# A change to a kernel

A Trainium2 kernel in raw Bass. Each change is traced through the code before it is run; then its result is given, and at the end why.

## The inputs

From the reference program:

~~~python
kernel_name = 'mk_cond_seq_d4_seqx_r4_36b2bd'
~~~

The reference program's inputs, by name, type and shape:

~~~text
x: float32 [64, 64, 256]
cond_256: float32 [64, 64]
L0_cond_norm_w: float32 [256, 64]
L0_cond_up_w: float32 [2048, 256]
L0_cond_down_w: float32 [256, 1024]
L1_cond_attn_gamma_w: float32 [256, 64]
L1_cond_attn_beta_w: float32 [256, 64]
L1_cond_W_q: float32 [256, 256]
L1_cond_W_k: float32 [256, 256]
L1_cond_W_v: float32 [256, 256]
L1_cond_W_o: float32 [256, 256]
L1_cond_attn_alpha_w: float32 [256, 64]
L1_cond_ffn_gamma_w: float32 [256, 64]
L1_cond_ffn_beta_w: float32 [256, 64]
L1_cond_gate_w: float32 [1024, 256]
L1_cond_hidden_w: float32 [1024, 256]
L1_cond_out_w: float32 [256, 1024]
L1_cond_out_b: float32 [256]
L1_cond_ffn_alpha_w: float32 [256, 64]
L2_cond_weight: float32 [256]
L2_cond_bias: float32 [256]
L2_cond_lin_w: float32 [256, 64]
L2_cond_lin_b: float32 [256]
L3_cond_Wd: float32 [128, 256]
L3_cond_bd: float32 [128]
L3_cond_Wu: float32 [256, 128]
L3_cond_bu: float32 [256]
L3_cond_Wdd: float32 [32768, 64]
L3_cond_bdd: float32 [32768]
L3_cond_Wdu: float32 [32768, 64]
L3_cond_bdu: float32 [32768]
~~~

## The kernel

This version passes the check below. Parts that the changes do not touch are left out, as marked.

~~~python
from contextlib import ExitStack
import numpy as np
import concourse.bass as bass
from concourse import mybir
F32 = mybir.dt.float32
F32R = mybir.dt.float32r
BF16 = mybir.dt.bfloat16
I32 = mybir.dt.int32
ALU = mybir.AluOpType
ACT = mybir.ActivationFunctionType
AX = mybir.AxisListType
P = 128
NB, L, D = 64, 64, 256
C = 64
FF = 1024
BN = 128
DC = D // P
FC = FF // P
TILES = NB * L // P
# ... lines 20 to 25 stand in the diff
    if isinstance(value, int) and value <= 0:
        return
    eng.wait_ge(sem, value)
def exists(index, count):
    return not isinstance(index, int) or 0 <= index < count
def at(index, size=1):
# ... lines 32 to 37 stand in the diff
    with eng.Fori(1, blocks // 2 - 1) as pair:
        for odd in range(2):
            body(pair * 2 + odd, odd)
    for n in range(blocks - 2, blocks + after):
        body(n, n % 2)
def three_pass(tensor, out, stationary, moving, start, stop):
    (s_hi, s_lo), (m_hi, m_lo) = stationary, moving
    tensor.matmul(out, s_hi, m_hi, start=start, stop=False)
    tensor.matmul(out, s_hi, m_lo, start=False, stop=False)
    return tensor.matmul(out, s_lo, m_hi, start=False, stop=stop)
def build(nc, x, cond_t, cond_w, vectors, masks, w_up, w_down, w_attn, w_ffn, w_hyper, w_base, out):
# ... lines 49 to 51 left out
    with ExitStack() as whole:
        def sem(name):
            return whole.enter_context(nc.semaphore(name))
        def sbuf(stack, name, shape, dtype=F32):
            return stack.enter_context(nc.sbuf_tensor(name, shape, dtype))
        def psum(stack, name, shape, dtype=F32):
            return stack.enter_context(nc.psum_tensor(name, shape, dtype))
        X = sbuf(whole, "X", [P, TILES, D])
        ident = sbuf(whole, "ident", [P, P])
# ... lines 61 to 63 left out
        mask = sbuf(whole, "mask", [P, 6])
        CT = sbuf(whole, "CT", [P, 8, DC, NB])
        l2_w2 = sbuf(whole, "l2_w2", [P, DC])
        sumsq = sbuf(whole, "sumsq", [P, TILES])
        rstd = sbuf(whole, "rstd", [P, TILES])
# ... lines 69 to 76 left out
        wb_hi = sbuf(whole, "wb_hi", [P, 4, 2, D], F32R)
        wb_lo = sbuf(whole, "wb_lo", [P, 4, 2, D], F32R)
        rsqrt_step = sem("rsqrt_step")
        rsqrt_count = [0]
        def rsqrt_all(dve, source, scale, eps):
            half_i, nh, y = newton[:, 0].bitcast(I32), newton[:, 1], newton[:, 2]
            t = newton[:, 0]
            def step(ins):
                rsqrt_count[0] += 1
                ins.then_inc(rsqrt_step, 1)
                dve.wait_ge(rsqrt_step, rsqrt_count[0])
# ... lines 88 to 224 left out
        with ExitStack() as s:
            xn = sbuf(s, "a_xn", [P, 4, D])
            h = sbuf(s, "a_h", [P, DC, 512])
            h_hi = sbuf(s, "a_h_hi", [P, 2, DC, 512], F32R)
            h_lo = sbuf(s, "a_h_lo", [P, 2, DC, 512], F32R)
# ... lines 230 to 243 left out
            tr_ps = psum(s, "a_tr_ps", [P, 2, 512])
# ... lines 245 to 258 left out
            with nc.Block() as block:
# ... lines 260 to 264 left out
                    def body(n, odd):
                        for t in range(4):
                            T = n * 4 + t
                            if exists(T, TILES):
                                load(T, t % 2)
                            if exists(T - 3, TILES):
                                wait(sp, hy_ev_act, T - 2)
                                wait(sp, hy_ev_dve, T - 2)
                                sp.dma_start(scratch[:, at((T - 3) * 1024, 1024)],
                                             hy_out[:, (t + 1) % 2]).then_inc(hy_st[(t + 1) % 2], 16)
# ... lines 275 to 279 left out
                    def body(n, odd):
                        for t in range(4):
                            T = n * 4 + t
                            if exists(T, TILES):
                                pool.wait_ge(hy_hi_made, T + 1)
                                wait(pool, hy_done, 2 * (T - 1))
                                pool.tensor_tensor(hy_lo[:, t % 2], hy_in[:, t % 2], hy_hi[:, t % 2].bitcast(F32),
                                                   ALU.subtract).then_inc(hy_lo_made, 1)
                            if t == 2 and exists(n + 1, BLOCKS):
                                wait(pool, hi_made, n + 2)
                                pool.tensor_tensor(h_lo[:, 1 - odd], h[:, :, :], h_hi[:, 1 - odd].bitcast(F32),
                                                   ALU.subtract).then_inc(lo_made, 1)
                    pipeline(pool, 1, BLOCKS, 0, body)
                @block.scalar
                def _(act):
                    act.activation(warm[:, :], neg_magic[:, :], ACT.Gelu)
                    def body(n, odd):
                        for t in range(4):
# ... lines 298 to 314 left out
                            if exists(T - 1, TILES):
# ... lines 316 to 319 left out
                                act.activation(hy_out[:, (t + 1) % 2, 0:512], hy_ps[:, :], ACT.Copy,
                                               scale=0.1).then_inc(hy_ev_act, 1)
# ... lines 322 to 388 left out
                def _(pe):
                    def up(T, n, odd, t, half):
                        wait(pe, prod_done, 2 * T - 1 + half)
                        if t == 0 and half == 0:
                            wait(pe, hi_made, n + 1)
                            wait(pe, lo_made, n + 1)
                        tok = slice(t * P, (t + 1) * P)
# ... lines 396 to 411 left out
                    def body(n, odd):
                        for t in range(4):
# ... lines 414 to 416 left out
                            if exists(T - 2, TILES):
                                wait(pe, qt_made, T - 1)
                                wait(pe, resid_done, T - 2)
# ... lines 420 to 423 left out
                            if t == 1 and exists(n + 1, BLOCKS):
                                wait(pe, xn_ready, n + 2)
                                for i in range(4):
                                    for c in range(DC):
                                        ins = pe.transpose(tr_ps[:, c, i * P:(i + 1) * P], xn[:, i, c * P:(c + 1) * P], ident[:, :])
                                ins.then_inc(norm_turned, 1)
# ... lines 430 to 433 left out
                            if exists(T - 1, TILES):
                                wait(pe, quant_done, T)
                                wait(pe, qt_made, T - 1)
                                wait(pe, h_made, n + (2 if t >= 1 else 1)) if not isinstance(n, int) else \
                                    wait(pe, h_made, min(BLOCKS, n + (2 if t >= 1 else 1)))
                                for f in range(FC):
                                    ins = pe.transpose(tr_ps[:, f // 4, (f % 4) * P:(f % 4 + 1) * P],
                                                       quant[:, (t + 1) % 2, f * P:(f + 1) * P], ident[:, :])
                                ins.then_inc(q_turned, 1)
                                hyper(T - 1, t + 1, 1)
                    pipeline(pe, 1, BLOCKS, 1, body)
        scope_a.close()
        if DEBUG == "A":
            return return_after_a(nc, X, out_tiles, whole)
        scope_bc = ExitStack()
        wc_hi = sbuf(scope_bc, "wc_hi", [P, 6 * FF], F32R)
        wc_lo = sbuf(scope_bc, "wc_lo", [P, 6 * FF], F32R)
        with ExitStack() as s:
            TOK = 256
            SEQ = TOK // L
            BLOCKS = NB // SEQ
            xn = sbuf(s, "b_xn", [P, 2, D])
            h = sbuf(s, "b_h", [P, DC, TOK])
            h_hi = sbuf(s, "b_h_hi", [P, 2, DC, TOK], F32R)
            h_lo = sbuf(s, "b_h_lo", [P, 2, DC, TOK], F32R)
            q_hi = sbuf(s, "b_q_hi", [P, 2, DC * SEQ, 2, L], F32R)
# ... lines 460 to 467 stand in the diff
            prob = sbuf(s, "b_prob", [P, 2, 8 * L])
            prob_t = sbuf(s, "b_prob_t", [P, 2, 4, P])
            s_max = sbuf(s, "b_s_max", [P, 2, 8])
            recip = sbuf(s, "b_recip", [P, 2, 8])
            o_norm = sbuf(s, "b_o_norm", [P, 2, 8, 16])
            o_hi = sbuf(s, "b_o_hi", [P, 2, 2, TOK], F32R)
            o_lo = sbuf(s, "b_o_lo", [P, 2, 2, TOK], F32R)
            y_t = sbuf(s, "b_y_t", [P, DC, TOK])
            sq = sbuf(s, "b_sq", [P, 2, D])
            PIECE = 6 * FF // BLOCKS
            wc_in = sbuf(s, "b_wc_in", [P, 2, PIECE])
            s_ps = [psum(s, f"b_s_ps{i}", [P, 512]) for i in range(2)]
            g_ps = [psum(s, f"b_g_ps{i}", [P, 512]) for i in range(2)]
# ... lines 481 to 494 stand in the diff
            o_turned, o_hi_made, o_lo_made = sem("b_o_turned"), sem("b_o_hi_made"), sem("b_o_lo_made")
            proj_done, yt_made, y_turned, resid_done, sq_done = (
                sem("b_proj_done"), sem("b_yt_made"), sem("b_y_turned"), sem("b_resid_done"), sem("b_sq_done"))
# ... lines 498 to 533 stand in the diff
                                               wc_hi[:, at(n * PIECE, PIECE)].bitcast(F32), ALU.subtract).then_inc(wc_made_lo, 1)
                    pipeline(pool, 2, BLOCKS, 0, body)
                @block.scalar
# ... lines 537 to 551 stand in the diff
                                wait(act, pv_done, B - 2)
                                act.activation(prob_t[:, (b + 1) % 2].rearrange("p a b -> p (a b)"), pt_ps[:, :],
                                               ACT.Identity).then_inc(pt_made, 1)
                            if exists(B, NB):
                                wait(act, shift_done, B + 1)
# ... lines 557 to 593 stand in the diff
                                    ins = act.activation(sq[:, i], X[:, at((n - 2) * 2 + i)], ACT.Square,
                                                         accum_out=sumsq[:, at((n - 2) * 2 + i)])
                                ins.then_inc(sq_done, 1)
# ... lines 597 to 710 stand in the diff
                                        ins = pe.matmul(o_ps[half * L:(half + 1) * L, i * 34:(i + 1) * 34],
                                                        prob_t[:, b % 2, i, half * L:(half + 1) * L],
                                                        v_bd[:, m_odd, (b + 2) % 4, :, :, c * 4 + half * 2 + pair].rearrange("p a b -> p (a b)"),
                                                        start=True, stop=True)
                                ins.then_inc(pv_done, 1)
                            if exists(B - 1, NB):
                                wait(pe, exp_done, B)
                                wait(pe, pt_made, B - 1)
# ... lines 719 to 768 stand in the diff
        wg = [w[:, 0:2 * FF].rearrange("p (c f) -> p c f", c=DC) for w in (wc_hi, wc_lo)]
        wh = [w[:, 2 * FF:4 * FF].rearrange("p (c f) -> p c f", c=DC) for w in (wc_hi, wc_lo)]
        wo = [w[:, 4 * FF:6 * FF].rearrange("p (f d) -> p f d", d=D) for w in (wc_hi, wc_lo)]
        with ExitStack() as s:
            TOK = 512
            SEQ = TOK // L
            BLOCKS = NB // SEQ
            STEPS = BLOCKS * FC
            xn = sbuf(s, "c_xn", [P, 4, D])
            h = sbuf(s, "c_h", [P, DC, TOK])
            h_hi = sbuf(s, "c_h_hi", [P, 2, DC, TOK], F32R)
            h_lo = sbuf(s, "c_h_lo", [P, 2, DC, TOK], F32R)
            silu = sbuf(s, "c_silu", [P, 2, TOK])
            act_f = sbuf(s, "c_act", [P, 2, TOK])
            act_hi = sbuf(s, "c_act_hi", [P, 4, TOK], F32R)
            act_lo = sbuf(s, "c_act_lo", [P, 4, TOK], F32R)
            y_t = sbuf(s, "c_y_t", [P, DC, TOK])
            u_ps = psum(s, "c_u_ps", [P, 4, 512])
            y_ps = psum(s, "c_y_ps", [P, DC, 512])
            tr_ps = psum(s, "c_tr_ps", [P, 2, 512])
            xn_ready, norm_turned, hg_made, h_made, hi_made, lo_made = (
                sem("c_xn_ready"), sem("c_norm_turned"), sem("c_hg_made"), sem("c_h_made"), sem("c_hi_made"), sem("c_lo_made"))
            up_done, silu_done, prod_done, act_hi_made, act_lo_made, down_done = (
                sem("c_up_done"), sem("c_silu_done"), sem("c_prod_done"), sem("c_act_hi_made"), sem("c_act_lo_made"), sem("c_down_done"))
            yt_made, y_turned, resid_done = sem("c_yt_made"), sem("c_y_turned"), sem("c_resid_done")
            with nc.Block() as block:
                @block.gpsimd
                def _(pool):
                    def body(n, odd):
                        if exists(n + 1, BLOCKS):
                            wait(pool, hi_made, n + 2)
                            pool.tensor_tensor(h_lo[:, 1 - odd], h[:, :, :], h_hi[:, 1 - odd].bitcast(F32),
                                               ALU.subtract).then_inc(lo_made, 1)
                    pipeline(pool, 1, BLOCKS, 0, body)
                @block.scalar
                def _(act):
                    act.activation(warm[:, :], ident[:, 0:1], ACT.Silu)
                    def body(n, odd):
                        for m in range(FC):
# ... lines 808 to 812 left out
                            if exists(M - 1, STEPS):
                                wait(act, prod_done, M)
                                wait(act, down_done, M - 4)
                                act.activation(act_hi[:, (m + 3) % 4], act_f[:, (m + 1) % 2], ACT.Identity).then_inc(act_hi_made, 1)
                            if m == 3 and exists(n + 1, BLOCKS):
                                wait(act, h_made, n + 2)
                                wait(act, up_done, FC * n)
                                wait(act, lo_made, n)
                                act.activation(h_hi[:, 1 - odd], h[:, :, :], ACT.Identity).then_inc(hi_made, 1)
                    pipeline(act, 1, BLOCKS, 1, body)
                @block.vector
                def _(dve):
                    rsqrt_all(dve, sumsq[:, :], 1.0 / D, 1e-6)
                    def body(n, odd):
                        for m in range(FC):
                            M = n * FC + m
                            if exists(M, STEPS):
# ... lines 830 to 832 left out
                                dve.tensor_tensor(act_f[:, m % 2], u_ps[:, 2 * (m % 2) + 1], silu[:, m % 2], ALU.mult).then_inc(prod_done, 1)
                            if exists(M - 1, STEPS):
                                wait(dve, act_hi_made, M)
                                dve.tensor_tensor(act_lo[:, (m + 3) % 4], act_f[:, (m + 1) % 2], act_hi[:, (m + 3) % 4].bitcast(F32),
                                                  ALU.subtract).then_inc(act_lo_made, 1)
# ... lines 838 to 843 left out
                            if m == 2 and exists(n + 1, BLOCKS):
                                wait(dve, norm_turned, n + 2)
                                wait(dve, lo_made, n + 1)
                                seqs = at((n + 1) * SEQ, SEQ)
                                h4 = h[:, :, :].rearrange("p c (b l) -> p c b l", l=L)
# ... lines 849 to 862 left out
                            if m == 4 and exists(n - 1, BLOCKS):
                                wait(dve, y_turned, n)
                                xs = X[:, at((n - 1) * 4, 4)]
# ... lines 866 to 917 left out
        with ExitStack() as s:
            TOK = 512
            SEQ = TOK // L
            BLOCKS = NB // SEQ
            xn = sbuf(s, "d_xn", [P, 4, D])
# ... lines 923 to 926 left out
            y_t = sbuf(s, "d_y_t", [P, DC, TOK])
            result = sbuf(s, "d_result", [P, 2, 4, D])
            tr_ps = psum(s, "d_tr_ps", [P, DC, 512])
# ... lines 930 to 935 left out
            xn_ready, norm_turned, xt_made, down_done, relu_done, up_done, yt_made, y_turned, res_made = (
# ... lines 937 to 941 left out
                    def body(n, odd):
                        if exists(n, BLOCKS):
                            wait(sp, down_done, n - 1)
                            for b in range(SEQ):
                                sp.dma_start(wd[:, odd, b].rearrange("p (c f) -> p c f", c=DC),
                                             scratch[at(n * SEQ + b), :].rearrange("a (c p f) -> (a p) c f", c=DC, p=P)).then_inc(w_ld[odd], 16)
                            wait(sp, up_done, n - 1)
                            sp.dma_start(wu[:, odd], scratch[at(NB + n * SEQ, SEQ), :].rearrange("b (p f) -> p b f", p=P)).then_inc(w_ld[odd], 16)
                        if exists(n - 2, BLOCKS):
                            wait(sp, res_made, n - 1)
                            sp.dma_start(out_tiles[:, at((n - 2) * 4, 4), :], result[:, odd]).then_inc(stored[odd], 16)
# ... lines 953 to 958 left out
                    def body(n, odd):
                        if exists(n, BLOCKS):
                            wait(pool, w_ld[odd], ((n - odd) // 2 + 1 if isinstance(n, int) else (n - odd) // 2 + 1) * LOADS)
                            pool.tensor_tensor(wu[:, odd], wu[:, odd], base[:, 1].unsqueeze(1).to_broadcast([P, SEQ, D]),
                                               ALU.add).then_inc(wu_made, 1)
# ... lines 964 to 966 left out
                    def body(n, odd):
                        if exists(n, BLOCKS):
                            wait(act, down_done, n + 1)
                            wait(act, up_done, n - 1)
                            act.activation(down[:, odd], dn_ps[:, :], ACT.Relu, bias=b_down).then_inc(relu_done, 1)
                        if exists(n - 1, BLOCKS):
                            wait(act, y_turned, n)
                            if exists(n - 3, BLOCKS):
                                act.wait_ge(stored[1 - odd], ((n - 1 - (1 - odd)) // 2) * 16)
                            act.activation(result[:, 1 - odd], out_ps[:, :, :].rearrange("p a (i d) -> p (a i) d", d=D),
                                           ACT.Copy).then_inc(res_made, 1)
# ... lines 978 to 1086 left out
    w_ffn = np.concatenate([chunked(i["L1_cond_gate_w"].T).reshape(P, -1), chunked(i["L1_cond_hidden_w"].T).reshape(P, -1),
                            chunked(i["L1_cond_out_w"].T).reshape(P, -1)], 1)
# ... lines 1089 to 1104 left out
~~~

## The check

Each version is built for the chip and then run in the instruction-level simulator with its race detector on. The run must end, and the outputs must be finite and agree with the reference within bounds. A version can fail by a data race, a semaphore race, a deadlock, NaN or inf, wrong values, a read of memory that it has not written, or a refusal by the build. The simulator fills memory that was never written with NaN and refuses most reads of bytes that still belong to an earlier tile.

## Change 1, to the kernel above

~~~diff
--- before.py
+++ after.py
@@ -20,6 +20,7 @@
 HYPER = BN * D
 MAGIC = 1.5 * 2.0 ** 23
 RSQRT_SEED = float(0x5F3759DF)
+RSQRT_STEPS = 4 + 3 * 3
 SCORE_SCALE = (16 / 256) ** 0.5
 C_NORM, C_AG, C_AB, C_AA, C_FG, C_FB, C_FA, C_LIN = range(8)
 def wait(eng, sem, value):
@@ -32,6 +33,8 @@
     if isinstance(index, int):
         return slice(index, index + size)
     return bass.ds(index, size)
+def of_parity(n, odd):
+    return (n - odd) // 2 + 1
 def pipeline(eng, before, blocks, after, body):
     for n in range(-before, 2):
         body(n, n % 2)
@@ -460,8 +463,8 @@
             q_lo = sbuf(s, "b_q_lo", [P, 2, DC * SEQ, 2, L], F32R)
             k_hi = sbuf(s, "b_k_hi", [P, DC * SEQ, L], F32R)
             k_lo = sbuf(s, "b_k_lo", [P, DC * SEQ, L], F32R)
-            km_hi = sbuf(s, "b_km_hi", [P, 2, DC * SEQ, 4, L], F32R)
-            km_lo = sbuf(s, "b_km_lo", [P, 2, DC * SEQ, 4, L], F32R)
+            km_hi = sbuf(s, "b_km_hi", [P, 2, 4, DC * SEQ, L], F32R)
+            km_lo = sbuf(s, "b_km_lo", [P, 2, 4, DC * SEQ, L], F32R)
             v_raw = sbuf(s, "b_v_raw", [P, 2, D])
             v_bd = sbuf(s, "b_v_bd", [P, 2, SEQ, 2, 17, 8])
             shifted = sbuf(s, "b_shifted", [P, 2, 8, L])
@@ -481,14 +484,15 @@
             pt_ps = psum(s, "b_pt_ps", [P, 512])
             o_ps = psum(s, "b_o_ps", [P, 512])
             tr_ps = psum(s, "b_tr_ps", [P, 512])
-            y_ps = psum(s, "b_y_ps", [P, 512])
+            ot_ps = psum(s, "b_ot_ps", [P, 512])
             O_SUMS = slice(0, 4 * 34)
-            O_TURN = slice(256, 384)
             xn_ready, norm_turned, hg_made, h_made, hi_made, lo_made = (
                 sem("b_xn_ready"), sem("b_norm_turned"), sem("b_hg_made"), sem("b_h_made"), sem("b_hi_made"), sem("b_lo_made"))
             q_done, k_done, v_done = sem("b_q_done"), sem("b_k_done"), sem("b_v_done")
             q_hi_made, q_lo_made, k_hi_made, k_lo_made = sem("b_q_hi_made"), sem("b_q_lo_made"), sem("b_k_hi_made"), sem("b_k_lo_made")
-            km_hi_made, km_lo_made, v_made = sem("b_km_hi_made"), sem("b_km_lo_made"), sem("b_v_made")
+            v_made = sem("b_v_made")
+            km_in = [sem(f"b_km_in{i}") for i in range(2)]
+            KM = 16 * 16
             score_done, max_done, shift_done, exp_done = sem("b_score_done"), sem("b_max_done"), sem("b_shift_done"), sem("b_exp_done")
             p_turned, pt_made, pv_done, recip_done, on_made = (
                 sem("b_p_turned"), sem("b_pt_made"), sem("b_pv_done"), sem("b_recip_done"), sem("b_on_made"))
@@ -498,36 +502,51 @@
             v_init, wc_made_hi, wc_made_lo = sem("b_v_init"), sem("b_wc_hi"), sem("b_wc_lo")
             wc_ld = [sem(f"b_wc_ld{i}") for i in range(2)]
             v_in = [sem(f"b_v_in{i}") for i in range(2)]
+            VM = 8 * 16
             with nc.Block() as block:
                 @block.sync
                 def _(sp):
-                    sp.wait_ge(v_init, 3)
-                    def body(n, odd):
+                    sp.wait_ge(v_init, 5)
+                    def body(n, odd):
+                        nxt = 1 - odd
                         if exists(n, BLOCKS):
                             wait(sp, wc_made_lo, n - 1)
                             sp.dma_start(wc_in[:, odd], w_ffn[:, at(n * PIECE, PIECE)]).then_inc(wc_ld[odd], 16)
                         if exists(n + 1, BLOCKS):
+                            wait(sp, score_done, 4 * n)
+                            for part, made, masked in ((k_hi, k_hi_made, km_hi), (k_lo, k_lo_made, km_lo)):
+                                wait(sp, made, n + 2)
+                                for j in range(4):
+                                    for half in range(2):
+                                        rows = slice(half * L + 16 * j, half * L + 16 * (j + 1))
+                                        sp.dma_start(masked[rows, nxt, j].rearrange("p a b -> p (a b)").bitcast(F32),
+                                                     part[rows, :, :].rearrange("p a b -> p (a b)").bitcast(F32)).then_inc(km_in[nxt], 16)
                             wait(sp, pv_done, 4 * n)
-                            for two in range(2):
-                                wait(sp, v_made, 2 * n + 3 + two)
-                                for i in range(2):
-                                    for j in range(2):
-                                        sp.dma_start(v_bd[j * L:(j + 1) * L, 1 - odd, 2 * two + i, j, 0:16].rearrange("p a b -> p (a b)"),
-                                                     v_raw[i * L:(i + 1) * L, two, j * P:(j + 1) * P]).then_inc(v_in[two], 16)
+                            wait(sp, v_made, n + 2)
+                            for i in range(SEQ):
+                                for j in range(2):
+                                    sp.dma_start(v_bd[j * L:(j + 1) * L, nxt, i, j, 0:16].rearrange("p a b -> p (a b)"),
+                                                 v_raw[(i % 2) * L:(i % 2 + 1) * L, i // 2, j * P:(j + 1) * P]).then_inc(v_in[nxt], 16)
                     pipeline(sp, 1, BLOCKS, 0, body)
                 @block.gpsimd
                 def _(pool):
                     pool.memset(v_bd[:, :, :, :, :, :].rearrange("p a b c d e -> p (a b c d e)"), 0.0).then_inc(v_init, 1)
+                    for masked in (km_hi, km_lo):
+                        pool.memset(masked[:, :, :, :, :].rearrange("p a b c d -> p (a b c d)").bitcast(F32), 0.0).then_inc(v_init, 1)
                     pool.wait_ge(v_init, 1)
                     for j in range(2):
                         pool.memset(v_bd[j * L:(j + 1) * L, :, :, j, 16].rearrange("p a b c -> p (a b) c"), 1.0).then_inc(v_init, 1)
-                    pool.wait_ge(v_init, 3)
-                    def body(n, odd):
-                        for b in range(SEQ):
-                            if b == 3 and exists(n + 2, BLOCKS):
-                                wait(pool, hi_made, n + 3)
-                                pool.tensor_tensor(h_lo[:, odd], h[:, :, :], h_hi[:, odd].bitcast(F32),
-                                                   ALU.subtract).then_inc(lo_made, 1)
+                    pool.wait_ge(v_init, 5)
+                    def body(n, odd):
+                        if exists(n + 2, BLOCKS):
+                            seqs = at((n + 2) * SEQ, SEQ)
+                            h4 = h[:, :, :].rearrange("p c (b l) -> p c b l", l=L)
+                            wait(pool, hg_made, n + 3)
+                            pool.tensor_tensor(h4, h4, CT[:, C_AB, :, seqs].unsqueeze(3).to_broadcast([P, DC, SEQ, L]),
+                                               ALU.add).then_inc(h_made, 1)
+                            wait(pool, hi_made, n + 3)
+                            pool.tensor_tensor(h_lo[:, odd], h[:, :, :], h_hi[:, odd].bitcast(F32),
+                                               ALU.subtract).then_inc(lo_made, 1)
                         if exists(n, BLOCKS):
                             wait(pool, wc_made_hi, n + 1)
                             pool.tensor_tensor(wc_lo[:, at(n * PIECE, PIECE)], wc_in[:, odd],
@@ -537,15 +556,14 @@
                 def _(act):
                     act.activation(warm[:, :], ident[:, 0:1], ACT.Exp)
                     def body(n, odd):
+                        nxt = 1 - odd
                         for b in range(SEQ):
                             B = n * SEQ + b
-                            if exists(B - 3, NB):
-                                m_odd = odd if b == 3 else 1 - odd
-                                col = slice(((b + 1) % 4) * L, ((b + 1) % 4) * L + L)
-                                wait(act, o_turned, B - 2)
-                                if b == 3:
-                                    wait(act, proj_done, n - 1)
-                                act.activation(o_hi[:, m_odd, :, col], o_ps[:, O_TURN].rearrange("p (a l) -> p a l", l=L),
+                            if exists(B - 4, NB):
+                                wait(act, o_turned, B - 3)
+                                if b == 0:
+                                    wait(act, proj_done, n - 2)
+                                act.activation(o_hi[:, nxt, :, b * L:(b + 1) * L], ot_ps[:, 0:P].rearrange("p (a l) -> p a l", l=L),
                                                ACT.Identity).then_inc(o_hi_made, 1)
                             if exists(B - 1, NB):
                                 wait(act, p_turned, B)
@@ -557,37 +575,38 @@
                                 wait(act, p_turned, B - 1)
                                 act.activation(prob[:, b % 2], shifted[:, b % 2].rearrange("p a b -> p (a b)"),
                                                ACT.Exp).then_inc(exp_done, 1)
+                            if b == 0 and exists(n + 2, BLOCKS):
+                                wait(act, norm_turned, n + 2)
+                                if isinstance(n, int) and n == -2:
+                                    act.wait_ge(rsqrt_step, 2 * RSQRT_STEPS)
+                                for i in range(2):
+                                    tile = (n + 2) * 2 + i
+                                    ins = act.activation(xn[:, i:i + 1], X[:, at(tile)], ACT.Identity, scale=rstd[:, at(tile)])
+                                ins.then_inc(xn_ready, 1)
                             if b == 0 and exists(n + 1, BLOCKS):
+                                wait(act, k_done, n + 2)
+                                wait(act, km_in[odd], of_parity(n, odd) * KM)
+                                act.activation(k_hi[:, :, :].rearrange("p a b -> p (a b)"), g_ps[1][:, :], ACT.Identity).then_inc(k_hi_made, 1)
+                            if b == 1 and exists(n + 1, BLOCKS):
                                 wait(act, q_done, n + 2)
                                 wait(act, score_done, 4 * n)
                                 for half in range(2):
-                                    ins = act.activation(q_hi[:, 1 - odd, :, half], g_ps[0][:, :].rearrange("p (a t) -> p a t", t=L),
+                                    ins = act.activation(q_hi[:, nxt, :, half], g_ps[0][:, :].rearrange("p (a t) -> p a t", t=L),
                                                          ACT.Identity, scale=mask[:, 4 + half:5 + half])
                                 ins.then_inc(q_hi_made, 1)
-                            if b == 1 and exists(n + 1, BLOCKS):
-                                wait(act, k_done, n + 2)
-                                wait(act, km_hi_made, n + 1)
-                                wait(act, km_lo_made, n + 1)
-                                act.activation(k_hi[:, :, :].rearrange("p a b -> p (a b)"), g_ps[1][:, :], ACT.Identity).then_inc(k_hi_made, 1)
-                                wait(act, k_hi_made, n + 2)
-                                wait(act, score_done, 4 * n)
-                                for j in range(4):
-                                    ins = act.activation(km_hi[:, 1 - odd, :, j], k_hi[:, :, :].bitcast(F32), ACT.Identity,
-                                                         scale=mask[:, j:j + 1])
-                                ins.then_inc(km_hi_made, 1)
-                            if b >= 2 and exists(n + 1, BLOCKS):
-                                wait(act, v_done, 2 * n + b + 1)
-                                wait(act, v_in[b % 2], 64 * (n + 1))
-                                act.activation(v_raw[:, b % 2], g_ps[b % 2][:, 0:D], ACT.Identity).then_inc(v_made, 1)
-                            if b == 3 and exists(n + 2, BLOCKS):
+                            if b == 2 and exists(n + 2, BLOCKS):
                                 wait(act, h_made, n + 3)
-                                wait(act, v_done, 2 * n + 2)
+                                wait(act, v_done, n + 1)
                                 wait(act, lo_made, n + 1)
                                 act.activation(h_hi[:, odd], h[:, :, :], ACT.Identity).then_inc(hi_made, 1)
-                            if b == 1 and exists(n, BLOCKS):
+                            if b == 2 and exists(n + 1, BLOCKS):
+                                wait(act, v_done, n + 2)
+                                wait(act, v_in[odd], of_parity(n, odd) * VM)
+                                act.activation(v_raw[:, :, :].rearrange("p a b -> p (a b)"), g_ps[1][:, :], ACT.Identity).then_inc(v_made, 1)
+                            if b == 3 and exists(n, BLOCKS):
                                 wait(act, wc_ld[odd], ((n - odd) // 2 + 1) * 16)
                                 act.activation(wc_hi[:, at(n * PIECE, PIECE)], wc_in[:, odd], ACT.Identity).then_inc(wc_made_hi, 1)
-                            if b == 2 and exists(n - 2, BLOCKS):
+                            if b == 3 and exists(n - 2, BLOCKS):
                                 wait(act, resid_done, n - 1)
                                 wait(act, sq_done, n - 2)
                                 for i in range(2):
@@ -597,114 +616,95 @@
                     pipeline(act, 2, BLOCKS, 2, body)
                 @block.vector
                 def _(dve):
-                    rsqrt_all(dve, sumsq[:, :], 1.0 / D, 1e-6)
-                    def body(n, odd):
+                    def body(n, odd):
+                        nxt = 1 - odd
                         for b in range(SEQ):
                             B = n * SEQ + b
-                            if exists(B - 3, NB):
-                                m_odd = odd if b == 3 else 1 - odd
-                                col = slice(((b + 1) % 4) * L, ((b + 1) % 4) * L + L)
-                                wait(dve, o_hi_made, B - 2)
-                                dve.tensor_tensor(o_lo[:, m_odd, :, col], o_ps[:, O_TURN].rearrange("p (a l) -> p a l", l=L),
-                                                  o_hi[:, m_odd, :, col].bitcast(F32), ALU.subtract).then_inc(o_lo_made, 1)
+                            if b == 3 and exists(n - 2, BLOCKS):
+                                wait(dve, y_turned, n - 1)
+                                xs = X[:, at((n - 2) * 2, 2)]
+                                dve.tensor_tensor(xs, tr_ps[:, :].rearrange("p (i d) -> p i d", d=D), xs, ALU.add).then_inc(resid_done, 1)
                             if exists(B, NB):
+                                wait(dve, shift_done, B)
                                 wait(dve, score_done, B + 1)
                                 scores = s_ps[b % 2][:, :].rearrange("p (a l) -> p a l", l=L)
-                                wait(dve, shift_done, B)
                                 dve.tensor_reduce(s_max[:, b % 2], scores, AX.X, ALU.max).then_inc(max_done, 1)
+                            if exists(B - 4, NB):
+                                wait(dve, o_hi_made, B - 3)
+                                dve.tensor_tensor(o_lo[:, nxt, :, b * L:(b + 1) * L], ot_ps[:, 0:P].rearrange("p (a l) -> p a l", l=L),
+                                                  o_hi[:, nxt, :, b * L:(b + 1) * L].bitcast(F32), ALU.subtract).then_inc(o_lo_made, 1)
+                            if exists(B, NB):
+                                wait(dve, exp_done, B - 1)
                                 wait(dve, max_done, B + 1)
-                                wait(dve, exp_done, B - 1)
                                 dve.tensor_tensor(shifted[:, b % 2], scores, s_max[:, b % 2].unsqueeze(2).to_broadcast([P, 8, L]),
                                                   ALU.subtract).then_inc(shift_done, 1)
+                            sums = o_ps[:, O_SUMS].rearrange("p (a f) -> p a f", f=17)
                             if exists(B - 2, NB):
+                                wait(dve, on_made, B - 2)
                                 wait(dve, pv_done, B - 1)
-                                sums = o_ps[:, O_SUMS].rearrange("p (a f) -> p a f", f=17)
-                                wait(dve, on_made, B - 2)
                                 dve.reciprocal(recip[:, b % 2], sums[:, :, 16]).then_inc(recip_done, 1)
+                            if b == 0 and exists(n - 2, BLOCKS):
+                                wait(dve, proj_done, n - 1)
+                                wait(dve, y_turned, n - 2)
+                                dve.tensor_tensor(y_t[:, :, :].rearrange("p c (b l) -> p c b l", l=L),
+                                                  tr_ps[:, :].rearrange("p (c b l) -> p c b l", c=DC, l=L),
+                                                  CT[:, C_AA, :, at((n - 2) * SEQ, SEQ)].unsqueeze(3).to_broadcast([P, DC, SEQ, L]),
+                                                  ALU.mult).then_inc(yt_made, 1)
+                            if b == 1 and exists(n + 2, BLOCKS):
+                                wait(dve, norm_turned, n + 3)
+                                wait(dve, lo_made, n + 2)
+                                dve.tensor_tensor(h[:, :, :].rearrange("p c (b l) -> p c b l", l=L),
+                                                  tr_ps[:, :].rearrange("p (c b l) -> p c b l", c=DC, l=L),
+                                                  CT[:, C_AG, :, at((n + 2) * SEQ, SEQ)].unsqueeze(3).to_broadcast([P, DC, SEQ, L]),
+                                                  ALU.mult).then_inc(hg_made, 1)
+                            if exists(B - 2, NB):
+                                wait(dve, o_turned, B - 3)
                                 wait(dve, recip_done, B - 1)
-                                wait(dve, o_turned, B - 3)
                                 dve.tensor_tensor(o_norm[:, b % 2], sums[:, :, 0:16],
                                                   recip[:, b % 2].unsqueeze(2).to_broadcast([P, 8, 16]), ALU.mult).then_inc(on_made, 1)
-                            if b == 0 and exists(n + 2, BLOCKS):
-                                wait(dve, norm_turned, n + 2)
-                                for i in range(2):
-                                    tile = (n + 2) * 2 + i
-                                    ins = dve.tensor_scalar(xn[:, i], X[:, at(tile)], rstd[:, at(tile)], None, ALU.mult)
-                                ins.then_inc(xn_ready, 1)
-                            if b == 0 and exists(n + 1, BLOCKS):
+                            if b == 1 and exists(n + 1, BLOCKS):
+                                wait(dve, k_hi_made, n + 2)
+                                wait(dve, km_in[odd], of_parity(n, odd) * KM)
+                                dve.tensor_tensor(k_lo[:, :, :].rearrange("p a b -> p (a b)"), g_ps[1][:, :],
+                                                  k_hi[:, :, :].rearrange("p a b -> p (a b)").bitcast(F32), ALU.subtract).then_inc(k_lo_made, 1)
+                            if b == 2 and exists(n + 1, BLOCKS):
                                 wait(dve, q_hi_made, n + 2)
                                 for half in range(2):
-                                    ins = dve.scalar_tensor_tensor(out=q_lo[:, 1 - odd, :, half], in0=g_ps[0][:, :].rearrange("p (a t) -> p a t", t=L),
-                                                                   scalar=mask[:, 4 + half:5 + half], in1=q_hi[:, 1 - odd, :, half].bitcast(F32),
+                                    ins = dve.scalar_tensor_tensor(out=q_lo[:, nxt, :, half], in0=g_ps[0][:, :].rearrange("p (a t) -> p a t", t=L),
+                                                                   scalar=mask[:, 4 + half:5 + half], in1=q_hi[:, nxt, :, half].bitcast(F32),
                                                                    op0=ALU.mult, op1=ALU.subtract)
                                 ins.then_inc(q_lo_made, 1)
-                            if b == 1 and exists(n + 1, BLOCKS):
-                                wait(dve, k_hi_made, n + 2)
-                                wait(dve, km_lo_made, n + 1)
-                                dve.tensor_tensor(k_lo[:, :, :].rearrange("p a b -> p (a b)"), g_ps[1][:, :],
-                                                  k_hi[:, :, :].rearrange("p a b -> p (a b)").bitcast(F32), ALU.subtract).then_inc(k_lo_made, 1)
-                                wait(dve, k_lo_made, n + 2)
-                                for j in range(4):
-                                    ins = dve.tensor_scalar(km_lo[:, 1 - odd, :, j], k_lo[:, :, :].bitcast(F32),
-                                                            mask[:, j:j + 1], None, ALU.mult)
-                                ins.then_inc(km_lo_made, 1)
-                            if b == 2 and exists(n + 2, BLOCKS):
-                                wait(dve, norm_turned, n + 3)
-                                wait(dve, lo_made, n + 2)
-                                h4 = h[:, :, :].rearrange("p c (b l) -> p c b l", l=L)
-                                seqs = at((n + 2) * SEQ, SEQ)
-                                dve.tensor_tensor(h4, tr_ps[:, :].rearrange("p (c b l) -> p c b l", c=DC, l=L),
-                                                  CT[:, C_AG, :, seqs].unsqueeze(3).to_broadcast([P, DC, SEQ, L]), ALU.mult).then_inc(hg_made, 1)
-                                wait(dve, hg_made, n + 3)
-                                dve.tensor_tensor(h4, h4, CT[:, C_AB, :, seqs].unsqueeze(3).to_broadcast([P, DC, SEQ, L]),
-                                                  ALU.add).then_inc(h_made, 1)
-                            if b == 2 and exists(n - 1, BLOCKS):
-                                wait(dve, proj_done, n)
-                                wait(dve, y_turned, n - 1)
-                                dve.tensor_tensor(y_t[:, :, :].rearrange("p c (b l) -> p c b l", l=L),
-                                                  y_ps[:, :].rearrange("p (c b l) -> p c b l", c=DC, l=L),
-                                                  CT[:, C_AA, :, at((n - 1) * SEQ, SEQ)].unsqueeze(3).to_broadcast([P, DC, SEQ, L]),
-                                                  ALU.mult).then_inc(yt_made, 1)
-                            if b == 3 and exists(n - 1, BLOCKS):
-                                wait(dve, y_turned, n)
-                                xs = X[:, at((n - 1) * 2, 2)]
-                                dve.tensor_tensor(xs, tr_ps[:, :].rearrange("p (i d) -> p i d", d=D), xs, ALU.add).then_inc(resid_done, 1)
-                    pipeline(dve, 2, BLOCKS, 1, body)
+                    rsqrt_all(dve, sumsq[:, :], 1.0 / D, 1e-6)
+                    pipeline(dve, 2, BLOCKS, 2, body)
                 @block.tensor
                 def _(pe):
-                    def project(n, odd, which):
+                    def project(n, odd, which, bank):
                         for o in range(DC):
                             for c in range(DC):
-                                ins = three_pass(pe, g_ps[which][:, o * TOK:(o + 1) * TOK],
+                                ins = three_pass(pe, g_ps[bank][:, o * TOK:(o + 1) * TOK],
                                                  (wb_hi[:, which, c, o * P:(o + 1) * P], wb_lo[:, which, c, o * P:(o + 1) * P]),
                                                  (h_hi[:, odd, c], h_lo[:, odd, c]), c == 0, c == DC - 1)
                         return ins
-                    def values(odd, bank, first):
-                        for c in range(DC):
-                            tok = slice(first * L, (first + 2) * L)
-                            ins = three_pass(pe, g_ps[bank][:, 0:D], (h_hi[:, odd, c, tok], h_lo[:, odd, c, tok]),
-                                             (wb_hi[:, 2, c], wb_lo[:, 2, c]), c == 0, c == DC - 1)
-                        return ins
-                    def body(n, odd):
+                    def body(n, odd):
+                        nxt = 1 - odd
                         for b in range(SEQ):
                             B = n * SEQ + b
                             if exists(B, NB):
                                 if b == 0:
                                     wait(pe, q_lo_made, n + 1)
-                                    wait(pe, km_hi_made, n + 1)
-                                    wait(pe, km_lo_made, n + 1)
+                                    wait(pe, km_in[odd], of_parity(n, odd) * KM)
                                 wait(pe, shift_done, B - 1)
                                 for c in range(DC):
                                     ins = three_pass(pe, s_ps[b % 2][:, c * 256:(c + 1) * 256],
                                                      [m[:, odd, c * SEQ + b].rearrange("p a b -> p (a b)") for m in (q_hi, q_lo)],
-                                                     [m[:, odd, c * SEQ + b] for m in (km_hi, km_lo)], True, True)
+                                                     [m[:, odd, :, c * SEQ + b] for m in (km_hi, km_lo)], True, True)
                                 ins.then_inc(score_done, 1)
                             if exists(B - 2, NB):
                                 wait(pe, pt_made, B - 1)
-                                if b % 2 == 0:
-                                    wait(pe, v_in[(b // 2 + 1) % 2], 64 * (n + b // 2))
-                                wait(pe, o_lo_made, B - 2)
-                                m_odd = odd if b >= 2 else 1 - odd
+                                m_odd = odd if b >= 2 else nxt
+                                if b == 2:
+                                    wait(pe, v_in[odd], of_parity(n, odd) * VM)
+                                wait(pe, on_made, B - 2)
                                 for i in range(4):
                                     c, pair = i // 2, i % 2
                                     for half in range(2):
@@ -719,50 +719,53 @@
                                 for i in range(4):
                                     ins = pe.transpose(pt_ps[:, i * P:(i + 1) * P], prob[:, (b + 1) % 2, i * P:(i + 1) * P], ident[:, :])
                                 ins.then_inc(p_turned, 1)
-                            if b == 1 and exists(n + 2, BLOCKS):
+                            if exists(n + 1, BLOCKS):
+                                if b == 0:
+                                    wait(pe, hi_made, n + 2)
+                                    wait(pe, lo_made, n + 2)
+                                    wait(pe, v_made, n + 1)
+                                    project(n + 1, nxt, 1, 1).then_inc(k_done, 1)
+                                elif b == 1:
+                                    wait(pe, q_lo_made, n + 1)
+                                    project(n + 1, nxt, 0, 0).then_inc(q_done, 1)
+                                elif b == 2:
+                                    wait(pe, k_lo_made, n + 2)
+                                    for i in range(2):
+                                        for c in range(DC):
+                                            tok = slice(i * P, (i + 1) * P)
+                                            ins = three_pass(pe, g_ps[1][:, i * D:(i + 1) * D], (h_hi[:, nxt, c, tok], h_lo[:, nxt, c, tok]),
+                                                             (wb_hi[:, 2, c], wb_lo[:, 2, c]), c == 0, c == DC - 1)
+                                    ins.then_inc(v_done, 1)
+                            if exists(B - 3, NB):
+                                wait(pe, on_made, B - 2)
+                                wait(pe, o_lo_made, B - 3)
+                                pe.transpose(ot_ps[:, 0:P], o_norm[:, (b + 1) % 2].rearrange("p a b -> p (a b)"), ident[:, :]).then_inc(o_turned, 1)
+                            if b == 0 and exists(n + 2, BLOCKS):
                                 wait(pe, xn_ready, n + 3)
-                                wait(pe, resid_done, n - 1)
+                                wait(pe, yt_made, n - 1)
                                 for c in range(DC):
                                     for i in range(2):
                                         ins = pe.transpose(tr_ps[:, c * TOK + i * P:c * TOK + (i + 1) * P], xn[:, i, c * P:(c + 1) * P], ident[:, :])
                                 ins.then_inc(norm_turned, 1)
-                            if exists(n + 1, BLOCKS):
-                                if b == 0:
-                                    wait(pe, hi_made, n + 2)
-                                    wait(pe, lo_made, n + 2)
-                                    wait(pe, v_made, 2 * n + 1)
-                                    project(n + 1, 1 - odd, 0).then_inc(q_done, 1)
-                                elif b == 1:
-                                    wait(pe, v_made, 2 * n + 2)
-                                    project(n + 1, 1 - odd, 1).then_inc(k_done, 1)
-                                elif b == 2:
-                                    wait(pe, q_lo_made, n + 2)
-                                    values(1 - odd, 0, 0).then_inc(v_done, 1)
-                                else:
-                                    wait(pe, k_lo_made, n + 2)
-                                    values(1 - odd, 1, 2).then_inc(v_done, 1)
-                            if b == 2 and exists(n - 1, BLOCKS):
-                                wait(pe, o_hi_made, 4 * n)
-                                wait(pe, o_lo_made, 4 * n)
+                            if b == 1 and exists(n - 2, BLOCKS):
                                 wait(pe, yt_made, n - 1)
-                                for o in range(DC):
-                                    for half in range(2):
-                                        ins = three_pass(pe, y_ps[:, o * TOK:(o + 1) * TOK],
-                                                         (wb_hi[:, 3, half, o * P:(o + 1) * P], wb_lo[:, 3, half, o * P:(o + 1) * P]),
-                                                         (o_hi[:, 1 - odd, half], o_lo[:, 1 - odd, half]), half == 0, half == 1)
-                                ins.then_inc(proj_done, 1)
-                            if exists(B - 2, NB):
-                                wait(pe, on_made, B - 1)
-                                pe.transpose(o_ps[:, O_TURN], o_norm[:, b % 2].rearrange("p a b -> p (a b)"), ident[:, :]).then_inc(o_turned, 1)
-                            if b == 3 and exists(n - 1, BLOCKS):
-                                wait(pe, yt_made, n)
                                 if exists(n + 2, BLOCKS):
-                                    wait(pe, h_made, n + 3)
+                                    wait(pe, hg_made, n + 3)
                                 for i in range(2):
                                     for c in range(DC):
                                         ins = pe.transpose(tr_ps[:, i * D + c * P:i * D + (c + 1) * P], y_t[:, c, i * P:(i + 1) * P], ident[:, :])
                                 ins.then_inc(y_turned, 1)
-                    pipeline(pe, 2, BLOCKS, 1, body)
+                            if b == 3 and exists(n - 1, BLOCKS):
+                                wait(pe, o_hi_made, 4 * n)
+                                wait(pe, o_lo_made, 4 * n)
+                                wait(pe, resid_done, n - 1)
+                                for o in range(DC):
+                                    for half in range(2):
+                                        ins = three_pass(pe, tr_ps[:, o * TOK:(o + 1) * TOK],
+                                                         (wb_hi[:, 3, half, o * P:(o + 1) * P], wb_lo[:, 3, half, o * P:(o + 1) * P]),
+                                                         (o_hi[:, nxt, half], o_lo[:, nxt, half]), half == 0, half == 1)
+                                ins.then_inc(proj_done, 1)
+                    pipeline(pe, 2, BLOCKS, 2, body)
         if DEBUG == "B":
             scope_bc.close()
             return return_after_a(nc, X, out_tiles, whole)
~~~

### Trace

1. Hunks in order.
- Constant `RSQRT_STEPS` = 13; helper `of_parity`.
- `km_hi`, `km_lo` reshaped to [P,2,4,8,64], still F32R.
- PSUM `y_ps` replaced by `ot_ps` (still 8 banks); `km_*_made` replaced by `km_in[0..1]`, `KM` = 256, `VM` = 128.
- SP: masked keys built by 16 SBUF-to-SBUF DMAs per block through `.bitcast(F32)`; `v_in` indexed by block parity; `v_init` target 5.
- Pool: two F32 memsets of `km_*`; the `C_AB` add on `h`.
- ACT: `xn` production, `k_hi`, `q_hi`, `h_hi`, `v_raw` re-slotted; `o_hi` from `ot_ps`.
- DVE: reordered; `y_t` and the residual read `tr_ps`; `after` = 2.
- PE: k, q, v projections into `g_ps[1]`, `g_ps[0]`, `g_ps[1]`; three kinds of writes plus the output projection share `tr_ps`; `after` = 2.

2. `v_init`. Pool issues three memsets (v_bd zero, km_hi, km_lo), each `then_inc(v_init, 1)`, then `pool.wait_ge(v_init, 1)`, then writes ones into `v_bd[..., 16]`. Before the change one increment stood ahead of this wait; now three do. Which increment meets value 1? All three come from the Pool queue. The Trainium skill, "TensorE: Matmul & The Clock Gate", gives GPSIMD as strict FIFO per Q7 core, and each memset spans all 128 partitions, so every core finishes the v_bd memset before the km memsets; value 1 then means the v_bd zeroing. A detector that treats the three increments as unordered could still call this ambiguous. Total is 1+2+2 = 5, matching both `wait_ge(v_init, 5)`. The doubt stays small.

3. `rsqrt_step`. ACT waits for `2 * RSQRT_STEPS` = 26 at n = -2. The counter is global and phase B's call is presumably the second. The body of `rsqrt_all` and phase A's calls are in lines left out, so 26 cannot be checked here.

4. `km_in` counts. BLOCKS = 16. SP body n writes block n+1 into slot `nxt`: 2 parts × 4 × 2 = 16 DMAs × 16 = 256 = KM. n = -1 has odd = 1, nxt = 0: `km_in[0]` reaches 256. PE n = 0 waits `of_parity(0,0)*KM` = 256; n = 1 waits `km_in[1]` ≥ 256; n = 15 waits 8×256. ACT n = -1 waits (−1−1)//2+1 = 0, skipped. Can block n+3's DMAs fill a wait for block n+1? They need `score_done` ≥ 4(n+2) and `k_hi_made` ≥ n+4, and both lie behind the waiters' own waits on that semaphore. Overwrite of slot `nxt` waits `score_done` 4n, the end of block n−1's scores. `k_hi` and `k_lo` are rewritten only after `km_in[odd]` is full. `v_in`: 8 DMAs × 16 = 128 = VM, same pattern, guarded by `pv_done` 4n.

5. Values in `km`. Rows half·64+16j.. +16 are copied to slot j; the rest stays zero from the memset, and the same rows are always rewritten. Whether this equals `mask[:, j]` depends on host code left out. The PE operand `m[:, odd, :, c*SEQ+b]` is [P,4,64], 256 columns, steps 512 and 1 inside the partition.

6. Dtype of the new writers. `km_hi` and `km_lo` are F32R tensors read by `pe.matmul` as F32R. Before, ACT and DVE wrote them with an F32R output. Now the only writers are `pool.memset(... .bitcast(F32))` and `sp.dma_start(... .bitcast(F32), ... .bitcast(F32))`. The Trainium skill, "DMA: Bandwidth & Descriptors", says a float32r destination always casts and casting is GpSimd-queue only; the bitcast avoids that for SP, so the DMA itself is a plain copy. The consequence is that an F32R matmul operand is produced by instructions whose output is plain F32. In every printed line of the passing kernel, each F32R buffer (`h_hi`, `h_lo`, `q_hi`, `act_lo`, `wc_hi`) is written under its F32R type, and `.bitcast(F32)` appears only on reads. This change is the first to write through the F32 view. The bits are already rounded, being copies of `k_hi`/`k_lo`, so values are right; whether the build accepts an unrounded producer, the Trainium skill does not say. This remains open.

7. `tr_ps` order. PE: norm transpose of block n+2 (n, b=0), y transpose of n−2 (n, b=1), projection of n−1 (n, b=3). DVE: `y_t` of n−2 (b=0), `hg` (b=1), residual of n−2 (b=3).
- Norm transpose waits `yt_made` n−1: projection output of n−2 read. Closed.
- y transpose waits `hg_made` n+3: norm data read. For n = 14, 15 no norm write exists.
- Projection waits `resid_done` n−1. For n = 1 that is 0; prior content is block 3's norm transpose (n=1, b=0), read by DVE `hg` at (1, b=1), with no y transpose at n = 1 to wait `hg_made`. Is the write ordered? PE at (1,2) waits `k_lo_made` ≥ 3, made at DVE (1,1) after `hg` in the same queue; ScalarE/VectorE queues are strict FIFO per the Trainium skill, "PSUM — Partial Sum Buffer". Ordered through the later instruction's completion.
- Norm at n = −1, 0, 1: `yt_made` wait is skipped. n = −1: PE earlier in b=0 waits `lo_made` ≥ 1, which follows `hg` of block 0 through Pool. n = 0, 1 likewise with n+2.

8. `g_ps`. k projection into bank 1 waits `v_made` n+1; v projection waits `k_lo_made` n+2 (after `k_hi`); q waits `q_lo_made` n+1. ACT and DVE reads are chained by `k_hi_made`, `q_hi_made`. `ot_ps`: transpose of B−3 waits `o_lo_made` B−3, covering item B−4; `o_lo` waits `o_hi_made`. `o_ps`: PV of B−2 waits `on_made` B−2, item B−3 normalised.

9. Cycle search in a middle trip, n = 2. PE (2,0): scores, then k projection needs `lo_made` 4, from Pool n = 1, needing `hi_made` 4 at ACT (1,2), needing `h_made` 4 and `v_done` 2: all earlier. Norm needs `xn_ready` 5 at ACT (2,0), after `exp` of B = 8, needing `shift_done` 9 from DVE (2,0), whose `o_lo` of item 4 needs `o_turned` 5 from PE (1,3). `yt_made` 1 at DVE (2,0) needs `proj_done` 1 at PE (1,3), which needs `o_lo_made` 4 from DVE (1,3), item 3, turned at PE (1,2). DVE (2,3) residual needs `y_turned` 1 from PE (2,1). ACT (2,2) `v_raw` waits `v_in[0]` 256, SP n = 1, needing `pv_done` 4 (PE (1,1)). No cycle appears. Tail: y transpose of block 15 at PE n = 17 and residual at DVE n = 17 exist with `after` = 2; `o_hi` for B−4 = 63 falls at n = 16.

10. `h`. DVE `hg` waits `lo_made` n+2; Pool add waits `hg_made` n+3; ACT `h_hi` waits `h_made` n+3, `v_done` n+1 (block n's last use of slot `odd`). Pool `h_lo` inherits that through `hi_made`. `xn` rewrite waits `norm_turned` n+2. X tiles of block n+2 are read long before their residual.

11. Weighing. Counts, slots and bank hand-offs close on printed lines. Open points, by when they are met: the F32-view writers of F32R matmul operands (step 6) would be met at the build, on every schedule, before any run; next the `wait_ge(v_init, 1)` behind three increments (step 2), then the unverified 26 (step 3). The step 6 departure from how every other F32R buffer is written is the strongest, though no printed rule settles it. The forecast is a refusal at build, with a pass the next most likely result.

Verdict before the run: the build refuses it (chance of passing: 36 in 100).

### Result

The version failed with a data race.

~~~text
RaceCondition: Serialization hazard (Pool instruction with Q7 core 4 writing SBUF partitions 64-79 then Pool instruction with Q7 core 0 writing SBUF partitions 64-79): the earlier instruction is Pool instruction #54 and engine Pool is only synchronized with Pool instructions through #52 when the current instruction issues; two Q7 cores both reading, or both writing, the same 16 SBUF partitions at the same time can corrupt data and hang the Pool engine (seen on trn2 hardware). Make the Pool engine wait for the earlier instruction's completion before it issues the current one.
Earlier instruction:
I-3878 :  PL Memset out=[dt.float32@b_km_lo_set:[[4096, 128], [1, 4096]]] mode=Const constant=0  update:S[b_v_init]++1
Current instruction:
I-3881 :  PL Memset out=[dt.float32@b_v_bd_set+139528:[[2176, 64], [272, 8], [1, 8]]] mode=Const constant=1065353216  update:S[b_v_init]++1
~~~

## Trying a fix

The message pairs the `b_km_lo` memset, #54, with a ones memset of `b_v_bd`, both on Pool. A Pool compute instruction counts its cores from its operand's start partition. The km_lo memset starts at 0, so core 4 writes partitions 64-79; the j = 1 ones memset starts at 64, so core 0 writes them. Queue order does not hold core 0 back for core 4. Change 1 put two memsets between the v_bd zeroing and `pool.wait_ge(v_init, 1)`, and that wait covers only the first increment: synchronized through #52. The wait must cover all three zeroing memsets before the ones memsets issue. Raising it to 3 suffices; the ones memsets write separate halves, and `wait_ge(v_init, 5)` follows them. The other printed Pool operands in this phase span all partitions.

~~~diff
--- before.py
+++ after.py
@@ -534,5 +534,5 @@
                     for masked in (km_hi, km_lo):
                         pool.memset(masked[:, :, :, :, :].rearrange("p a b c d -> p (a b c d)").bitcast(F32), 0.0).then_inc(v_init, 1)
-                    pool.wait_ge(v_init, 1)
+                    pool.wait_ge(v_init, 3)
                     for j in range(2):
                         pool.memset(v_bd[j * L:(j + 1) * L, :, :, j, 16].rearrange("p a b c -> p (a b) c"), 1.0).then_inc(v_init, 1)
~~~

The value 3 is reached only when the v_bd, km_hi and km_lo memsets have completed, and the ones memsets add their two increments after the wait, so 3 cannot be met early and the total stays 5. No tile or semaphore is added. The run stopped near the start of the phase, so a later fault may be hidden: the unverified 26 on `rsqrt_step`, or a hand-off in `tr_ps`. The printed hand-offs close, so a pass is likelier. Chance of passing: 75 in 100.

The patched version passed the check.

The run confirms that waiting for 3 removes the race, and that no further fault shows in the simulator; the patched version was not run on a chip. The patch cures the fault with a real completion wait and keeps the change whole. It gives up only the overlap of the ones memsets with the two `km` memsets. The `j = 1` memset needed no wait on the `j = 0` one, since they write separate halves.

## Why change 1 failed

The deciding rule is in the race message, and the Trainium skill, "GPSIMD Engine Reference", agrees that consecutive Pool instructions do not order the cores. It holds even where the two instructions write different tensors. In the passing kernel the same wait covered the only full-width memset ahead of the ones memsets. On a chip, whether the two cores meet depends on timing.

The trace in hindsight. Step 2 reached the line and asked the wrong question: "Which increment meets value 1?" Its answer, the `v_bd` zeroing, fits the message. It never asked what was still running after the wait. "each memset spans all 128 partitions" holds for the three zero memsets, not for the ones memsets, which write `v_bd[j * L:(j + 1) * L, ...]`. The step named the ones memsets but never looked at where they start, and one starts at partition 64, so its close, "The doubt stays small", was wrong. The slice and the count (1 awaited, 3 issued) were printed.

Step 6 suspected a refusal for F32-view writers of `km_hi` and `km_lo`. The failing version got past the build, and the patched version keeps those writers and passed, so step 11 ranked a non-fault first. The 26 of step 3 brought neither a deadlock nor a reported race in the patched version. That pass also bears out the counts and hand-offs in steps 4 and 7 to 10. Step 1 miscounted the writers of `tr_ps`: they are the norm transposes, the `y_t` transposes and the output projection, three in all, as step 7 has them.

To carry over. When Pool instructions are inserted ahead of an existing Pool self-wait, recount the wait value. The cores are counted from the start partition of each operand, so compare the start partitions.
